# Moving the query normalisation and transposition of the cross-attention ahead of the first key group, on PE, ScalarE, VectorE and their shared semaphores

A Trainium2 kernel in raw Bass, reviewed for correctness before it was run.

## The reference

~~~python
import numpy as np
import jax
import jax.numpy as jnp
def _softmax(x, axis=-1):
    return jax.nn.softmax(x, axis=axis)
def _gelu(x):
    return jax.nn.gelu(x, approximate=True)
def _silu(x):
    return jax.nn.silu(x)
def _sigmoid(x):
    return jax.nn.sigmoid(x)
def _layernorm(x, axis=-1, eps=1e-05):
    m = jnp.mean(x, axis=axis, keepdims=True)
    v = jnp.var(x, axis=axis, keepdims=True)
    return (x - m) / jnp.sqrt(v + eps)
def _scatter_add(tgt, idx, src, axis=0):
    return tgt.at[idx].add(src)
def _segment_sum(src, seg, n):
    return jax.ops.segment_sum(src, seg, n)
kernel_name = 'mk_perceiver_d1_seqx_r8_101271'
def setup_inputs(seed: int=0):
    np.random.seed(seed)
    _w = jnp.asarray
    def _rec_inputs():
        import jax
        import jax.numpy as jnp
        _rk = jax.random.key(seed)
        x = -0.0003929 + 0.9999 * jax.random.normal(jax.random.fold_in(_rk, 1), (2, 128, 256), jnp.float32)
        _lenS = 128 - jax.random.randint(jax.random.fold_in(_rk, 7), (2,), 0, max(1, 128 // 4) + 1, jnp.int32)
        _lenS2 = 2048 - jax.random.randint(jax.random.fold_in(_rk, 8), (2,), 0, max(1, 2048 // 4) + 1, jnp.int32)
        _ctx_2048P = jax.random.normal(jax.random.fold_in(_rk, 11), (2, 16, 256), jnp.float32)
        _ctx_2048c = jax.random.dirichlet(jax.random.fold_in(_rk, 511), 0.3 * jnp.ones((16,), jnp.float32), (2, 2048))
        _ctx_2048t = jnp.einsum('bsk,bkd->bsd', _ctx_2048c, _ctx_2048P)
        _ctx_2048t = _ctx_2048t * jax.lax.rsqrt(jnp.mean(jnp.square(_ctx_2048t)) + 1e-12) * 0.953939
        ctx_2048 = -0.000514642 + 1.00011 * (_ctx_2048t + 0.3 * jax.random.normal(jax.random.fold_in(_rk, 611), (2, 2048, 256), jnp.float32))
        return (x, ctx_2048)
    x, ctx_2048 = _rec_inputs()
    def _L0_xattn_setup():
        import jax, jax.numpy as jnp
        import numpy as np
        DIM = 256
        NHEADS = 32
        HEAD_DIM = DIM // NHEADS
        EPS = 1e-06
        def _rmsnorm(t):
            return t * jax.lax.rsqrt(jnp.mean(t * t, axis=-1, keepdims=True) + EPS)
        key = jax.random.key(seed)
        kx, kc, kq, kk, kv = jax.random.split(key, 5)
        x = jax.random.normal(kx, (2, 512, DIM), dtype=jnp.float32)
        context = jax.random.normal(kc, (2, 64, DIM), dtype=jnp.float32)
        std = 0.02
        Wq = jax.random.normal(kq, (DIM, DIM), dtype=jnp.float32) * std
        Wk = jax.random.normal(kk, (DIM, DIM), dtype=jnp.float32) * std
        Wv = jax.random.normal(kv, (DIM, DIM), dtype=jnp.float32) * std
        return {'x': x, 'context': context, 'Wq': Wq, 'Wk': Wk, 'Wv': Wv}
    _L0_xattn_all = _L0_xattn_setup()
    _L0_xattn_in = {k: v for k, v in _L0_xattn_all.items() if k in ('Wq', 'Wk', 'Wv')}
    del _L0_xattn_all
    def _L0_attn_setup():
        import jax, jax.numpy as jnp
        import numpy as np
        EMB = 256
        HEADS = 16
        key = jax.random.key(seed)
        k_x, k_wqkv, k_bqkv, k_wo, k_bo = jax.random.split(key, 5)
        B, S, E = (2, 256, EMB)
        x = jax.random.normal(k_x, (B, S, E), dtype=jnp.float32)
        W_qkv = jax.random.normal(k_wqkv, (E, 3 * E), dtype=jnp.float32) * 0.02
        b_qkv = jax.random.normal(k_bqkv, (3 * E,), dtype=jnp.float32) * 0.02
        W_out = jax.random.normal(k_wo, (E, E), dtype=jnp.float32) * 0.02
        b_out = jax.random.normal(k_bo, (E,), dtype=jnp.float32) * 0.02
        return {'x': x, 'W_qkv': W_qkv, 'b_qkv': b_qkv, 'W_out': W_out, 'b_out': b_out}
    _L0_attn_all = _L0_attn_setup()
    _L0_attn_in = {k: v for k, v in _L0_attn_all.items() if k in ('W_qkv', 'b_qkv', 'W_out', 'b_out')}
    del _L0_attn_all
    def _L0_ffn_setup():
        import jax, jax.numpy as jnp
        import numpy as np
        HIDDEN = 256
        FFN = 176
        N_EXPERTS = 64
        TOP_K = 6
        N_SHARED = 2
        SHARED_FFN = FFN * N_SHARED
        ROUTED_SCALING = 1.0
        EPS = 1e-20
        def _moe_forward(x, gate_w, w_gate_up, w_down, ws_gate_up, ws_down):
            T = x.shape[0]
            logits = jnp.einsum('th,eh->te', x.astype(jnp.float32), gate_w.astype(jnp.float32))
            scores = jax.nn.softmax(logits, axis=-1)
            topk_w, topk_ids = jax.lax.top_k(scores, TOP_K)
            topk_w = topk_w / (jnp.sum(topk_w, axis=-1, keepdims=True) + EPS)
            topk_w = topk_w * ROUTED_SCALING
            comb = jnp.zeros((T, N_EXPERTS), dtype=x.dtype)
            comb = comb.at[jnp.arange(T)[:, None], topk_ids].add(topk_w.astype(x.dtype))
            gu = jnp.einsum('th,efh->tef', x, w_gate_up)
            g, u = (gu[..., :FFN], gu[..., FFN:])
            act = jax.nn.silu(g) * u
            act = act * comb[:, :, None]
            routed = jnp.einsum('tef,ehf->th', act, w_down)
            sgu = jnp.einsum('th,fh->tf', x, ws_gate_up)
            sg, su = (sgu[..., :SHARED_FFN], sgu[..., SHARED_FFN:])
            shared = jnp.einsum('tf,hf->th', jax.nn.silu(sg) * su, ws_down)
            return routed + shared
        key = jax.random.key(seed)
        k0, k1, k2, k3, k4, k5 = jax.random.split(key, 6)
        hidden_states = jax.random.normal(k0, (1, 32, HIDDEN), dtype=jnp.float32)
        gate_w = jax.random.normal(k1, (N_EXPERTS, HIDDEN), dtype=jnp.float32) * 0.05
        w_gate_up = jax.random.normal(k2, (N_EXPERTS, 2 * FFN, HIDDEN), dtype=jnp.float32) * 0.02
        w_down = jax.random.normal(k3, (N_EXPERTS, HIDDEN, FFN), dtype=jnp.float32) * 0.02
        ws_gate_up = jax.random.normal(k4, (2 * SHARED_FFN, HIDDEN), dtype=jnp.float32) * 0.02
        ws_down = jax.random.normal(k5, (HIDDEN, SHARED_FFN), dtype=jnp.float32) * 0.02
        return {'hidden_states': hidden_states, 'gate_w': gate_w, 'w_gate_up': w_gate_up, 'w_down': w_down, 'ws_gate_up': ws_gate_up, 'ws_down': ws_down}
    _L0_ffn_all = _L0_ffn_setup()
    _L0_ffn_in = {k: v for k, v in _L0_ffn_all.items() if k in ('gate_w', 'w_gate_up', 'w_down', 'ws_gate_up', 'ws_down')}
    del _L0_ffn_all
    return {'x': x, 'ctx_2048': ctx_2048, 'L0_xattn_Wq': _L0_xattn_in['Wq'], 'L0_xattn_Wk': _L0_xattn_in['Wk'], 'L0_xattn_Wv': _L0_xattn_in['Wv'], 'L0_attn_W_qkv': _L0_attn_in['W_qkv'], 'L0_attn_b_qkv': _L0_attn_in['b_qkv'], 'L0_attn_W_out': _L0_attn_in['W_out'], 'L0_attn_b_out': _L0_attn_in['b_out'], 'L0_ffn_gate_w': _L0_ffn_in['gate_w'], 'L0_ffn_w_gate_up': _L0_ffn_in['w_gate_up'], 'L0_ffn_w_down': _L0_ffn_in['w_down'], 'L0_ffn_ws_gate_up': _L0_ffn_in['ws_gate_up'], 'L0_ffn_ws_down': _L0_ffn_in['ws_down']}
def reference(x, ctx_2048, L0_xattn_Wq, L0_xattn_Wk, L0_xattn_Wv, L0_attn_W_qkv, L0_attn_b_qkv, L0_attn_W_out, L0_attn_b_out, L0_ffn_gate_w, L0_ffn_w_gate_up, L0_ffn_w_down, L0_ffn_ws_gate_up, L0_ffn_ws_down):
    import jax
    import jax.numpy as jnp
    def _L0_xattn_ref(x, context, Wq, Wk, Wv):
        import jax, jax.numpy as jnp
        import numpy as np
        DIM = 256
        NHEADS = 32
        HEAD_DIM = DIM // NHEADS
        EPS = 1e-06
        def _rmsnorm(t):
            return t * jax.lax.rsqrt(jnp.mean(t * t, axis=-1, keepdims=True) + EPS)
        b, n, _ = x.shape
        m = context.shape[1]
        q = x @ Wq.T
        k_raw = context @ Wk.T
        v_raw = context @ Wv.T
        q = q.reshape(b, n, NHEADS, HEAD_DIM).transpose(0, 2, 1, 3)
        kv = jnp.concatenate([k_raw, v_raw], axis=-1)
        kv = kv.reshape(b, m, NHEADS, HEAD_DIM, 2)
        k = kv[..., 0].transpose(0, 2, 1, 3)
        v = kv[..., 1].transpose(0, 2, 1, 3)
        q = _rmsnorm(q)
        k = _rmsnorm(k)
        scale = HEAD_DIM ** (-0.5)
        scores = jnp.einsum('bhnd,bhmd->bhnm', q, k) * scale
        attn = jax.nn.softmax(scores, axis=-1)
        out = jnp.einsum('bhnm,bhmd->bhnd', attn, v)
        return out.transpose(0, 2, 1, 3).reshape(b, n, NHEADS * HEAD_DIM)
    def _L0_attn_ref(x, W_qkv, b_qkv, W_out, b_out):
        import jax, jax.numpy as jnp
        import numpy as np
        EMB = 256
        HEADS = 16
        B, S, E = x.shape
        H = HEADS
        dh = E // H
        qkv = x @ W_qkv + b_qkv
        qkv = qkv.reshape(B, S, H, 3 * dh).transpose(0, 2, 1, 3)
        q, k, v = jnp.split(qkv, 3, axis=-1)
        q = q / jnp.asarray(dh, q.dtype) ** 0.5
        scores = jnp.einsum('bhqd,bhkd->bhqk', q, k)
        weights = jax.nn.softmax(scores, axis=-1)
        attn = jnp.einsum('bhqk,bhkd->bhqd', weights, v)
        attn = attn.transpose(0, 2, 1, 3).reshape(B, S, E)
        return attn @ W_out + b_out
    def _L0_ffn_ref(hidden_states, gate_w, w_gate_up, w_down, ws_gate_up, ws_down):
        import jax, jax.numpy as jnp
        import numpy as np
        HIDDEN = 256
        FFN = 176
        N_EXPERTS = 64
        TOP_K = 6
        N_SHARED = 2
        SHARED_FFN = FFN * N_SHARED
        ROUTED_SCALING = 1.0
        EPS = 1e-20
        def _moe_forward(x, gate_w, w_gate_up, w_down, ws_gate_up, ws_down):
            T = x.shape[0]
            logits = jnp.einsum('th,eh->te', x.astype(jnp.float32), gate_w.astype(jnp.float32))
            scores = jax.nn.softmax(logits, axis=-1)
            topk_w, topk_ids = jax.lax.top_k(scores, TOP_K)
            topk_w = topk_w / (jnp.sum(topk_w, axis=-1, keepdims=True) + EPS)
            topk_w = topk_w * ROUTED_SCALING
            comb = jnp.zeros((T, N_EXPERTS), dtype=x.dtype)
            comb = comb.at[jnp.arange(T)[:, None], topk_ids].add(topk_w.astype(x.dtype))
            gu = jnp.einsum('th,efh->tef', x, w_gate_up)
            g, u = (gu[..., :FFN], gu[..., FFN:])
            act = jax.nn.silu(g) * u
            act = act * comb[:, :, None]
            routed = jnp.einsum('tef,ehf->th', act, w_down)
            sgu = jnp.einsum('th,fh->tf', x, ws_gate_up)
            sg, su = (sgu[..., :SHARED_FFN], sgu[..., SHARED_FFN:])
            shared = jnp.einsum('tf,hf->th', jax.nn.silu(sg) * su, ws_down)
            return routed + shared
        B, S, H = hidden_states.shape
        x = hidden_states.reshape(-1, H)
        out = _moe_forward(x, gate_w, w_gate_up, w_down, ws_gate_up, ws_down)
        return out.reshape(B, S, H)
    x = x + _L0_xattn_ref(_layernorm(x, axis=-1), ctx_2048, L0_xattn_Wq, L0_xattn_Wk, L0_xattn_Wv)
    x = x + _L0_attn_ref(_layernorm(x, axis=-1), L0_attn_W_qkv, L0_attn_b_qkv, L0_attn_W_out, L0_attn_b_out)
    x = x + _L0_ffn_ref(_layernorm(x, axis=-1), L0_ffn_gate_w, L0_ffn_w_gate_up, L0_ffn_w_down, L0_ffn_ws_gate_up, L0_ffn_ws_down)
    return x
_drawn_inputs = setup_inputs
def setup_inputs(seed=0):
    import zlib
    import numpy as np
    out = dict(_drawn_inputs(seed))
    spreads = {}
    factors = {'L0_attn_W_qkv': 2.924,
     'L0_attn_b_qkv': 8.0,
     'L0_attn_W_out': 2.696,
     'L0_attn_b_out': 2.956,
     'L0_ffn_gate_w': 7.936,
     'L0_ffn_w_gate_up': 6.595,
     'L0_ffn_w_down': 6.671,
     'L0_ffn_ws_gate_up': 2.882,
     'L0_ffn_ws_down': 2.871}
    for name, (base, spread) in spreads.items():
        noise = np.random.default_rng([zlib.crc32(name.encode()), seed]).standard_normal(out[name].shape)
        drawn = base * np.exp(spread * noise) if base else spread * noise
        out[name] = jnp.asarray(drawn.astype(out[name].dtype))
    for name, factor in factors.items():
        out[name] = (out[name] * factor).astype(out[name].dtype)
    return out
~~~

## The kernel before

This version passed the check below.

Parts that the change does not touch are left out, as marked.

~~~python
from contextlib import ExitStack
import concourse.bass as bass
from concourse import mybir
P = 128
B = 2
D = 256
KT = D // P
TOK = B * P
CTX = 2048
XH, XD = 32, 8
NG = XH // 4
CHUNKS = B * CTX // P
GRP = 4
GROUPS = CHUNKS // GRP
CPB = CTX // P
PAIRS = CPB // 2
VW = XD + 1
SH, SD = 16, 16
SQ = SH // 4
SVW = SD + 1
E, FFN, TOPK = 64, 176, 6
ROUTED_TILES = E * FFN // P
SHARED_TILES = 3
TILES = ROUTED_TILES + SHARED_TILES
TILE_W = 2 * KT * P + D
SLOTS = 4
LN_EPS, RMS_EPS, TOPK_EPS = 1e-5, 1e-6, 1e-20
QK_UP = 64.0
KBD_DVE = 5
AV_DOWN = 2.0 ** -6
COMB_UP = 1024.0
W_UP = 64.0
X_UP = 16.0
ACT_UP = 16.0
CTX_UP = 16.0
WKV_UP = 64.0
SEED = 0.68 * 2.0 ** -65
ALU = mybir.AluOpType
ACT = mybir.ActivationFunctionType
AX = mybir.AxisListType.X
# ... lines 41 to 43 left out
UNITS = [(0, 0), (0, 1)]
# ... lines 45 to 47 left out
class Steps:
    def __init__(self, eng, sem):
        self.eng, self.sem, self.base, self.n = eng, sem, 0, 0
    def __call__(self, ins):
        ins.then_inc(self.sem, 1)
        self.n += 1
    def wait(self):
        self.eng.wait_ge(self.sem, self.base + self.n)
    def wait_older(self, younger):
        self.eng.wait_ge(self.sem, self.base + self.n - younger)
    def then(self, ins):
        self(ins)
        self.wait()
    def enter(self, i, first, per_turn):
        self.start, self.per = self.base + self.n, per_turn
# ... lines 63 to 66 left out
def perceiver(nc, x, ctxT, wq, wkv, wqk, wsv, bqk, bv, wout, bout, gate, moe, out):
    with ExitStack() as stack:
        def sb(name, shape, dt=F32):
            return stack.enter_context(nc.sbuf_tensor(name, shape, dt))
        def ps(name, shape, dt=F32):
            return stack.enter_context(nc.psum_tensor(name, shape, dt))
        def sem(name):
            return stack.enter_context(nc.semaphore(name))
# ... lines 75 to 111 left out
        HALVES = ((0, 0), (0, 1), (1, 0))
# ... lines 113 to 192 left out
        def _(sp):
# ... lines 194 to 199 left out
            load_ctx(1, 1)
            for dst, src in ((wqk_sb[:, :, :, :], wqk), (wsv_sb[:, :, :], wsv), (bqk_sb[:, :], bqk), (bv_sb[:, :], bv.partition_broadcast(P)),
                             (wout_sb[:, :, :], wout), (bout_sb[:, :], bout.partition_broadcast(P)), (gate_sb[:, :, :], gate)):
                sp.dma_start(dst, src).then_inc(attn_in, 16)
            with sp.Fori(0, GROUPS // 2 - 1) as i:
                for slot in range(2):
                    sp.wait_ge(ctx_lo, 2 * i + slot + 1)
                    load_ctx(slot, 2 * i + 2 + slot)
            def load_tile(slot, t):
                sp.dma_start(ring[:, slot, :], moe[t, :, :]).then_inc(moe_in[slot], 16)
            sp.wait_ge(av_ready, 2 * NG)
            for t in range(SLOTS):
                load_tile(t, t)
# ... lines 213 to 225 left out
        def _(pool):
            nc.gpsimd.memset(ident[:, :], 0.0).then_inc(ident_zero, 1)
            pool.wait_ge(ident_zero, 1)
            nc.gpsimd.affine_select(out=ident[:, :], in_=ident[:, :], compare_op=ALU.not_equal, fill=1.0, base=0,
                                    pattern=[[-1, P]], channel_multiplier=1).then_inc(ident_done, 1)
            nc.gpsimd.memset(v_all[:, :, :, :].rearrange("p g c (h d) -> p (g c h) d", d=VW)[:, :, XD:VW],
                             1.0).then_inc(ident_done, 1)
            nc.gpsimd.memset(own_rows[:, :], 1.0).then_inc(own_done, 1)
# ... lines 234 to 237 left out
            nc.gpsimd.affine_select(out=own_rows[:, :], in_=own_rows[:, :], compare_op=ALU.is_ge, fill=0.0,
                                    base=SD - 1, pattern=[[SD, P // SD]], channel_multiplier=-1).then_inc(own_done, 1)
            pool.wait_ge(av_taken, 2 * NG)
            nc.gpsimd.memset(onehot[0:E, :], 1.0).then_inc(onehot_step, 1)
            pool.wait_ge(onehot_step, 1)
# ... lines 243 to 245 left out
            nc.gpsimd.affine_select(out=onehot[0:E, :], in_=onehot[0:E, :], compare_op=ALU.is_ge, fill=0.0,
                                    base=FFN - 1, pattern=[[-1, E * FFN]],
                                    channel_multiplier=FFN).then_inc(onehot_step, 1)
        @block.tensor
        def _(pe):
            def turn_h(n, src, ready, turned):
                pe.wait_ge(ready, n)
                for kt in range(KT):
                    for b in range(B):
                        last = nc.tensor.transpose(sc[0][:, (kt * B + b) * P:(kt * B + b + 1) * P],
                                                   src[:, b, kt * P:(kt + 1) * P], ident[:, :])
                last.then_inc(turned, 1)
            def rows(bank, b, w, width, at):
                o = bank[:, at:at + width]
                for kt in range(KT):
                    last = nc.tensor.matmul(o, hT[:, kt, b * P:(b + 1) * P], w[:, kt, :],
                                            start=(kt == 0), stop=(kt == KT - 1))
                return last
            def project(slot, grp, c):
                if c == 0:
                    pe.wait_ge(ctx_lo, grp + 1)
                if not (isinstance(grp, int) and grp == 0 and c < 2):
                    pe.wait_ge(kv_taken, grp * GRP + c - 1)
                for kt in range(KT):
                    for n, (ch, wh) in enumerate(HALVES):
                        at = kt * GRP * P + c * P
                        last = nc.tensor.matmul(pj[c % 2][:, :], ctx_hl[:, slot, ch, at:at + P], wkv_hl[:, wh, kt, :],
                                                start=(kt == 0 and n == 0), stop=(kt == KT - 1 and n == 2))
                last.then_inc(kv_ready, 1)
            def turn_keys(slot, grp, c):
                if c == 0:
                    pe.wait_ge(normed, grp + 1)
                if isinstance(grp, int) and grp == 1 and c < 2:
                    pe.wait_ge(q_taken, c + 1)
                elif not (isinstance(grp, int) and grp == 0 and c < 2):
                    pe.wait_ge(turn_free, grp * GRP + c - 1)
                dst = (turn_bank, av)[c % 2][:, :].bitcast(F16)
                for g in range(NG):
                    src = k32[:, slot, c * XH + 4 * g:c * XH + 4 * g + 4, :].rearrange("p h r -> p (h r)")
                    last = nc.tensor.transpose(dst[:, g * P:(g + 1) * P], src, ident_h[:, :])
                last.then_inc(turned, 1)
            def keep_warm(n):
                for _ in range(n):
                    nc.tensor.matmul(sc[1][:, 512:512 + P], ident[:, :], ident[:, :], start=True, stop=True)
            pe.wait_ge(ident_done, 1)
            keep_warm(16)
            pe.wait_ge(wkv_lo, 1)
            for c in range(GRP):
                project(0, 0, c)
            turn_h(1, h, h_ready, hT_turned)
            for c in range(2):
                project(1, 1, c)
            pe.wait_ge(hT_ready, 1)
            pe.wait_ge(wq_in, 16)
            for b in range(B):
                last = rows(sc[1], b, wq_sb, D, at=b * D)
            last.then_inc(q_ready, 1)
            for c in range(2, GRP):
                project(1, 1, c)
            def turn_queries():
                pe.wait_ge(q_normed, 1)
                for b in range(B):
                    pe.wait_ge(turn_free, GRP - 1 + b)
                    dst = (turn_bank, av)[b][:, :].bitcast(F16)
                    for g in range(NG):
                        src = q32[:, b * XH + 4 * g:b * XH + 4 * g + 4, :].rearrange("p h r -> p (h r)")
                        last = nc.tensor.transpose(dst[:, g * P:(g + 1) * P], src, ident_h[:, :])
                    last.then_inc(q_turned, 1)
            def project_and_turn(i):
                for slot in range(2):
                    for c in range(GRP):
                        project(slot, 2 * i + slot, c)
                        turn_keys(slot, 2 * i + slot - 2, c)
                    if isinstance(i, int) and slot == 0:
                        turn_queries()
            project_and_turn(1)
            with pe.Fori(2, GROUPS // 2) as i:
                project_and_turn(i)
            def scores(slot, cp):
                for half in range(2):
                    c = 2 * cp + half
                    last = nc.tensor.matmul(sc[cp % 2][:, half * 512:(half + 1) * 512],
                                            k_stage[:, slot, c * P:(c + 1) * P], q_stage[:, slot, :],
                                            start=True, stop=True)
                last.then_inc(scores_ready, 1)
            def weigh(slot, cp):
                for two in range(2):
                    for half in range(2):
                        j = 2 * two + half
                        last = nc.tensor.matmul(
                            pj[slot][32 * j:32 * j + 2 * VW, 0:2 * P],
                            v_stage[:, slot, 2 * cp + half, two * 2 * VW:(two + 1) * 2 * VW],
                            probs[:, cp % 4, half * 512 + two * 256:half * 512 + (two + 1) * 256],
                            start=(cp == 0), stop=(cp == PAIRS - 1), tile_position=(0, 32 * j), skip_group_check=True)
                if cp == PAIRS - 1:
                    last.then_inc(av_ready, 1)
            def unit(n, slot, more=True, turn=None):
                for cp in range(PAIRS):
                    pe.wait_ge(probs_ready, PAIRS * n + cp + 1)
                    if cp + 2 < PAIRS:
                        scores(slot, cp + 2)
                    elif more:
                        if cp + 2 == PAIRS:
                            pe.wait_ge(staged, n + 2)
                        scores(1 - slot, cp + 2 - PAIRS)
                    weigh(slot, cp)
                    if turn is not None and cp < GRP:
                        turn_keys(turn % 2, turn, cp)
            def merge(b):
                for g in range(NG):
                    n = UNITS.index((b, g))
                    pe.wait_ge(av_taken, n + 1)
                    for ab in range(2):
                        for half in range(2):
                            last = nc.tensor.matmul(
                                (turn_bank, av)[b][:, (2 * g + ab) * 2 * VW:(2 * g + ab + 1) * 2 * VW],
                                av_hl[:, n, half, ab * P:(ab + 1) * P],
                                pick[:, ab, :, :].rearrange("p t d -> p (t d)"), start=(half == 0), stop=(half == 1))
                last.then_inc(merged, 1)
            pe.wait_ge(kv_taken, CHUNKS)
# ... lines 366 to 368 left out
            scores(0, 1)
            unit(0, 0, turn=GROUPS - 2)
            unit(1, 1, turn=GROUPS - 1)
            with pe.Fori(1, NG - 1) as i:
                for slot in range(2):
                    unit(2 * i + slot, slot)
            unit(2 * NG - 2, 0)
            merge(0)
            unit(2 * NG - 1, 1, more=False)
            merge(1)
            keep_warm(18)
# ... lines 380 to 382 left out
            for qk in (1, 0):
                for half in range(KT):
                    for kt in range(KT):
                        last = nc.tensor.matmul(sc[1][:, qk * 512 + half * TOK:qk * 512 + (half + 1) * TOK],
                                                wqk_sb[:, kt, KT * qk + half, :], hT[:, kt, :],
                                                start=(kt == 0), stop=(kt == KT - 1))
                last.then_inc(qkv_ready, 1)
# ... lines 390 to 392 left out
            def self_scores(u):
                b, s = u // SQ, u % SQ
                if u >= 4:
                    pe.wait_ge(s_shifted, u - 3)
                nc.tensor.matmul(sc[u // 2 % 2][:, u % 2 * 512:(u % 2 + 1) * 512],
                                 qT[:, s // 2, b * P:(b + 1) * P],
                                 kbd[:, b, s // 2, s % 2 * 4:s % 2 * 4 + 4, :].rearrange("p j n -> p (j n)"),
# ... lines 400 to 441 left out
            def up(s, t, routed=True):
# ... lines 443 to 445 left out
                for gu in range(2):
                    for kt in range(KT):
                        at = (gu * KT + kt) * P
                        for n, (wh, xh) in enumerate(HALVES):
                            last = nc.tensor.matmul(bank[:, gu * TOK:(gu + 1) * TOK], w_hl[:, slot, wh, at:at + P],
                                                    xT_hl[:, xh, kt, :], start=(kt == 0 and n == 0),
                                                    stop=(kt == KT - 1 and n == len(HALVES) - 1))
                if routed:
                    if not (isinstance(t, int) and t < 2):
                        pe.wait_ge(weighed, t - 1)
                    last = nc.tensor.matmul((turn_bank, av)[s % 2][:, 0:TOK], onehot[:, bass.ts(t - SHARED_TILES, P)],
                                            combT[:, :], start=True, stop=True)
                last.then_inc(up_ready, 1)
            def down(s, t):
                slot = s % SLOTS
                pe.wait_ge(alo_ready, t + 1)
                for b in range(B):
                    for n, (ah, wh) in enumerate(HALVES):
                        last = nc.tensor.matmul(pj[b][:, 0:D], act_hl[:, slot, ah, b * P:(b + 1) * P],
                                                w_hl[:, slot, wh, 2 * KT * P:TILE_W],
                                                start=(isinstance(t, int) and t == 0 and n == 0),
                                                stop=(isinstance(t, int) and t == TILES - 1 and n == len(HALVES) - 1),
                                                skip_group_check=True)
                last.then_inc(down_done, 1)
# ... lines 470 to 473 left out
            for b in range(B):
                last = nc.tensor.transpose(av[:, :].bitcast(F16)[:, b * P:(b + 1) * P],
                                           comb_hl[:, b, :, :].rearrange("p t e -> p (t e)"), ident_h[:, :])
            last.then_inc(comb_turned, 1)
            pe.wait_ge(combT_ready, 1)
# ... lines 479 to 493 left out
        def _(act):
            def take_kv(slot, grp, c):
                act.wait_ge(kv_ready, grp * GRP + c + 1)
                if c == 0 and not (isinstance(grp, int) and grp < 2):
                    act.wait_ge(normed, grp - 1)
                src, down = pj[c % 2], 1.0 / (CTX_UP * WKV_UP)
                nc.scalar.activation(ksq[:, slot, c * D:(c + 1) * D], src[:, 0:D], ACT.Square, scale=down)
                nc.scalar.activation(kraw[:, slot, c * D:(c + 1) * D], src[:, 0:D], ACT.Copy, scale=down)
                dst = v_all[:, :, bass.ds(grp * GRP + c, 1), :].rearrange(
                    "p g c (h d) -> p g (c h) d", h=4)[:, :, :, 0:XD]
                nc.scalar.activation(dst, src[:, D:2 * D].rearrange("p (g h d) -> p g h d", g=NG, h=4),
                                     ACT.Copy, scale=down).then_inc(kv_taken, 1)
            def take_keys(grp, c):
                act.wait_ge(turned, grp * GRP + c + 1)
                src = (turn_bank, av)[c % 2][:, :].bitcast(F16).rearrange("p (g n) -> p g n", g=NG)
                nc.scalar.activation(kT[:, :, bass.ts(grp * GRP + c, P)], src, ACT.Copy).then_inc(turn_free, 1)
            def roots(nth, n):
                act.wait_ge(sums_ready, nth)
                nc.scalar.activation(rs_x[:, 0:n], rs_h[:, 0:n], ACT.Sqrt, scale=1.0 / XD,
                                     bias=rms_eps).then_inc(roots_ready, 1)
            act.wait_ge(eps_set, 2)
            nc.scalar.activation(root_out, ln_eps, ACT.Sqrt)
            act.wait_ge(wkv_in, 16)
            nc.scalar.activation(wkv_hl[:, 0, :, :], wkv_sb[:, :, :], ACT.Copy, scale=WKV_UP).then_inc(wkv_hi, 1)
            act.wait_ge(ctx_in[0], 16)
            nc.scalar.activation(ctx_hl[:, 0, 0, :], ctx_in_sb[:, 0, :, :].rearrange("p k n -> p (k n)"), ACT.Copy,
                                 scale=CTX_UP).then_inc(ctx_hi, 1)
            act.wait_ge(sums_ready, 1)
            nc.scalar.activation(rs_x[:, 0:B], mv[:, :, 1], ACT.Sqrt, bias=ln_eps).then_inc(roots_ready, 1)
            act.wait_ge(ident_done, 2)
            for c in range(GRP):
                take_kv(0, 0, c)
            for c in range(2):
                take_kv(1, 1, c)
            act.wait_ge(q_ready, 1)
            nc.scalar.activation(q_sq, sc[1][:, 0:B * D], ACT.Square)
            nc.scalar.activation(q_raw, sc[1][:, 0:B * D], ACT.Copy).then_inc(q_out, 1)
            roots(2, GRP * XH)
            take_kv(1, 1, 2)
            take_kv(1, 1, 3)
            def take_queries(b):
                act.wait_ge(q_turned, b + 1)
                src = (turn_bank, av)[b][:, :].bitcast(F16).rearrange("p (g n) -> p g n", g=NG)
                nc.scalar.activation(q_all[:, :, b, :], src, ACT.Copy).then_inc(q_taken, 1)
            def take_both(i):
                for slot in range(2):
                    for c in range(GRP):
                        take_kv(slot, 2 * i + slot, c)
                        take_keys(2 * i + slot - 2, c)
                        if isinstance(i, int) and slot == 0 and c == 0:
                            roots(3, B * XH)
                        if isinstance(i, int) and slot == 0 and c == GRP - 1:
                            for b in range(B):
                                take_queries(b)
                        if c == (GRP - 1 if isinstance(i, int) and slot == 0 else 0):
                            roots(2 * i + slot + 2, GRP * XH)
            take_both(1)
            with act.Fori(2, GROUPS // 2) as i:
                take_both(i)
            roots(GROUPS + 2, GRP * XH)
            def exp_unit(n, turned_grp=None):
                for cp in range(PAIRS):
                    act.wait_ge(scores_ready, PAIRS * n + cp + 1)
                    nc.scalar.activation(probs[:, cp % 4, :], sc[cp % 2][:, :], ACT.Exp,
                                         scale=XD ** -0.5 / QK_UP ** 2).then_inc(probs_ready, 1)
                    if turned_grp is not None and 1 <= cp <= GRP:
                        take_keys(turned_grp, cp - 1)
            exp_unit(0, turned_grp=GROUPS - 2)
            exp_unit(1, turned_grp=GROUPS - 1)
            with act.Fori(1, NG) as i:
                for slot in range(2):
                    exp_unit(2 * i + slot)
            def split_hi(s, t, loads):
                slot = s % SLOTS
                act.wait_ge(moe_in[slot], loads)
                if not (isinstance(t, int) and t < SLOTS):
                    act.wait_ge(down_done, t - SLOTS + 1)
                nc.scalar.activation(w_hl[:, slot, 0, :], ring[:, slot, :], ACT.Copy, scale=W_UP).then_inc(whi_ready, 1)
            act.wait_ge(av_taken, 2 * NG)
            for t in range(SHARED_TILES):
                split_hi(t, t, 16)
            act.wait_ge(qkv_ready, 1)
            for half in range(KT):
                last = nc.scalar.activation(kTs[:, half, :], sc[1][:, 512 + half * TOK:512 + (half + 1) * TOK],
                                            ACT.Identity, bias=bqk_sb[:, KT + half:KT + half + 1])
            last.then_inc(kT_plain, 1)
            act.wait_ge(kT_plain, 1)
# ... lines 581 to 601 left out
            def silu(s, t):
                act.wait_ge(up_ready, t + 1)
                if not (isinstance(t, int) and t < 2):
                    act.wait_ge(weighed, t - 1)
                slot = s % SLOTS
# ... lines 607 to 627 left out
        def _(dve):
            step = Steps(dve, dve_step)
            v = nc.vector
            def newton_by_column(n):
# ... lines 632 to 636 left out
                for _ in range(3):
                    for c in range(n):
                        step(v.scalar_tensor_tensor(out=t_[:, c:c + 1], in0=y_[:, c:c + 1], scalar=h_[:, c:c + 1],
                                                    in1=y_[:, c:c + 1], op0=ALU.mult, op1=ALU.mult))
                    step.wait()
                    step.then(v.scalar_tensor_tensor(out=y_, in0=t_, scalar=1.5, in1=y_, op0=ALU.add, op1=ALU.mult))
            def layernorm(batches=range(B), first=False):
                b0, n = batches[0], len(batches)
                for b in batches:
                    step(v.bn_stats(stats[:, b, :], xres[:, b, :]))
                step.wait()
                if first:
                    for b in batches:
# ... lines 650 to 652 left out
                    step.then(v.reciprocal(rs_y[:, 0:B], rs_x[:, 0:B]))
                else:
                    for b in batches:
                        step(v.bn_aggr(mv[:, b, :], stats[:, b, :]))
                    step.wait()
                    step.then(v.tensor_scalar(rs_x[:, 0:n], mv[:, b0:b0 + n, 1], LN_EPS, None, ALU.add))
                    newton_by_column(n)
# ... lines 660 to 664 left out
            def take_hT(n, turned, ready):
                dve.wait_ge(turned, n)
                v.tensor_copy(hT[:, :, :].rearrange("p k t -> p (k t)"), sc[0][:, 0:512]).then_inc(ready, 1)
            def ask_roots(sq, heads):
                v.tensor_reduce(rs_h[:, 0:heads], sq.rearrange("p (h d) -> p h d", d=XD), AX,
                                ALU.add).then_inc(sums_ready, 1)
            def normalise(nth, raw, hi_lo, heads, lo_at):
                dve.wait_ge(roots_ready, nth)
                step.then(v.reciprocal(rs_y[:, 0:heads], rs_x[:, 0:heads]))
                n3 = kn[:, 0:heads * XD].rearrange("p (h d) -> p h d", d=XD)
                raw3 = raw.rearrange("p (h d) -> p h d", d=XD)
                parts = [slice(n * heads // 2, (n + 1) * heads // 2) for n in range(2)]
                for n, hs in enumerate(parts):
                    step(v.scalar_tensor_tensor(out=n3[:, hs, :], in0=raw3[:, hs, :], scalar=QK_UP,
                                                in1=rs_y[:, hs].unsqueeze(2).broadcast_to([P, heads // 2, XD]),
                                                op0=ALU.mult, op1=ALU.mult))
                for hs in parts:
                    step.wait_older(1)
                    step(v.tensor_copy(hi_lo[:, hs, 0:XD], n3[:, hs, :]))
                for hs in parts:
                    step.wait_older(1)
                    step(v.tensor_tensor(hi_lo[:, hs, lo_at:lo_at + XD], n3[:, hs, :], hi_lo[:, hs, 0:XD],
                                         ALU.subtract))
                return parts
            def may_split(slot, grp, loads):
                dve.wait_ge(ctx_in[slot], loads)
                if not (isinstance(grp, int) and grp < 2):
                    dve.wait_ge(kv_ready, GRP * (grp - 1))
            def split_ctx_hi(slot):
                src = ctx_in_sb[:, slot, :, :].rearrange("p k n -> p (k n)")
                step(v.tensor_scalar(ctx_hl[:, slot, 0, :], src, CTX_UP, None, ALU.mult))
            def split_ctx_lo(slot):
                src = ctx_in_sb[:, slot, :, :].rearrange("p k n -> p (k n)")
                v.scalar_tensor_tensor(out=ctx_hl[:, slot, 1, :], in0=src, scalar=CTX_UP, in1=ctx_hl[:, slot, 0, :],
                                       op0=ALU.mult, op1=ALU.subtract).then_inc(ctx_lo, 1)
            v.memset(ln_eps, LN_EPS).then_inc(eps_set, 1)
            v.memset(rms_eps, RMS_EPS).then_inc(eps_set, 1)
            dve.wait_ge(ident_done, 1)
            step(v.tensor_copy(ident_h[:, :], ident[:, :]))
            idv = ident[:, :].rearrange("p (t half n) -> p t half n", t=2, half=2)
            for ab in range(2):
                step(v.tensor_tensor(pick[:, ab, :, :], idv[:, :, 0, ab * VW:(ab + 1) * VW],
                                     idv[:, :, 1, ab * VW:(ab + 1) * VW], ALU.add))
            dve.wait_ge(wkv_hi, 1)
            v.scalar_tensor_tensor(out=wkv_hl[:, 1, :, :].rearrange("p k n -> p (k n)"),
                                   in0=wkv_sb[:, :, :].rearrange("p k n -> p (k n)"), scalar=WKV_UP,
                                   in1=wkv_hl[:, 0, :, :].rearrange("p k n -> p (k n)"),
                                   op0=ALU.mult, op1=ALU.subtract).then_inc(wkv_lo, 1)
            dve.wait_ge(ctx_hi, 1)
            split_ctx_lo(0)
            dve.wait_ge(x_in, 16)
            layernorm(first=True)
            may_split(1, 1, 16)
            split_ctx_hi(1)
            step.wait()
            split_ctx_lo(1)
            take_hT(1, hT_turned, hT_ready)
            may_split(0, 2, 32)
            split_ctx_hi(0)
            step.wait()
            split_ctx_lo(0)
            def ask_key_roots(slot, grp):
                dve.wait_ge(kv_taken, GRP * grp + GRP)
                ask_roots(ksq[:, slot, :], GRP * XH)
            def normalise_keys(slot, grp):
                if grp >= 2:
                    dve.wait_ge(turned, GRP * grp - GRP)
                for hs in normalise(grp + 3 if grp else 2, kraw[:, slot, :], k32[:, slot, :, :], GRP * XH, XD):
                    step.wait_older(1)
                    last = v.tensor_copy(k32[:, slot, hs, 2 * XD:], k32[:, slot, hs, 0:2 * XD])
                    if hs.stop < GRP * XH:
                        step(last)
                last.then_inc(normed, 1)
            def stage(slot, b, g):
                v.tensor_copy(k_stage[:, slot, :], kT[:, bass.ds(g, 1), b * CTX:(b + 1) * CTX].rearrange(
                    "p g n -> p (g n)"))
                v.tensor_copy(v_stage[:, slot, :, :].rearrange("p c n -> p (c n)"),
                              v_all[:, bass.ds(g, 1), b * CPB:(b + 1) * CPB, :].rearrange("p g c n -> p (g c n)"))
                for j in range(4):
                    rows = slice(32 * j, 32 * j + 32)
                    last = v.tensor_copy(q_stage[rows, slot, j * P:(j + 1) * P],
                                         q_all[rows, bass.ds(g, 1), b, :].rearrange("p g n -> p (g n)"))
                last.then_inc(staged, 1)
            def prepare_queries():
                dve.wait_ge(q_out, 1)
                ask_roots(q_sq, B * XH)
                normalise(3, q_raw, q32, B * XH, 2 * XD)
                step.wait()
                q_halves = q32.rearrange("p h (half two d) -> p h half two d", half=2, two=2)
                v.tensor_copy(q_halves[:, :, :, 1, :], q_halves[:, :, :, 0, :]).then_inc(q_normed, 1)
                step(v.memset(q_stage[:, :, :], 0.0))
            for grp in range(GROUPS):
                if 1 < grp < GROUPS - 2:
                    may_split(grp % 2, grp + 2, 16 * (1 + (grp + 2) // 2))
                    split_ctx_hi(grp % 2)
                ask_key_roots(grp % 2, grp)
                if 1 < grp < GROUPS - 2:
                    step.wait()
                    split_ctx_lo(grp % 2)
                if grp == GROUPS - 2:
                    dve.wait_ge(q_taken, B)
                    dve.wait_ge(turn_free, CPB)
                    stage(0, *UNITS[0])
                if grp == GROUPS - 1:
                    for b in range(B):
                        last = v.memset(pj[b][:, :], 0.0)
                    last.then_inc(sums_cleared, 1)
                normalise_keys(grp % 2, grp)
                if grp == 0:
                    may_split(1, 3, 32)
                    split_ctx_hi(1)
                    step.wait()
                    split_ctx_lo(1)
                    prepare_queries()
            stage(1, *UNITS[1])
            def take_av(n, slot):
                dve.wait_ge(av_ready, n + 1)
                src, to = pj[slot][:, 0:2 * P], av_hl[:, bass.ds(n, 1), :, :]
                hi, lo = (to[:, :, half, :].rearrange("p u n -> p (u n)") for half in range(2))
                step.then(v.tensor_scalar(hi, src, AV_DOWN, None, ALU.mult))
                v.scalar_tensor_tensor(out=lo, in0=src, scalar=AV_DOWN, in1=hi, op0=ALU.mult,
                                       op1=ALU.subtract).then_inc(av_taken, 1)
            dve.wait_ge(turn_free, CHUNKS)
            with dve.Fori(0, NG - 2) as i:
                step.enter(i, 0, B)
                take_av(2 * i, 0)
                stage(0, 1, i)
                take_av(2 * i + 1, 1)
                stage(1, 0, i + 2)
            step.leave(NG - 2)
            for n in range(2 * NG - 4, 2 * NG - 2):
                take_av(n, n % 2)
                stage(n % 2, *UNITS[n + 2])
            take_av(2 * NG - 2, 0)
            for b in range(B):
                if b == B - 1:
                    take_av(2 * NG - 1, 1)
                dve.wait_ge(merged, b + 1)
                got = (turn_bank, av)[b][:, 0:XH * VW].rearrange("p (g ab t d) -> p g t ab d", g=NG, ab=2, t=2)
                rec = srec[:, b, :].rearrange("p (g t ab) -> p g t ab", g=NG, t=2)
                step.then(v.reciprocal(rec, got[:, :, :, :, XD]))
                new = h[:, b, :].rearrange("p (g t ab d) -> p g t ab d", g=NG, t=2, ab=2)
                for ab in range(2):
                    step(v.tensor_tensor(new[:, :, :, ab, :], got[:, :, :, ab, 0:XD],
                                         rec[:, :, :, ab].unsqueeze(3).broadcast_to([P, NG, 2, XD]), ALU.mult))
                step.wait()
                step.then(v.tensor_tensor(xres[:, b, :], xres[:, b, :], h[:, b, :], ALU.add))
                layernorm(range(b, b + 1))
# ... lines 813 to 830 left out
            dve.wait_ge(qkv_ready, 2)
            for half in range(KT):
                last = v.tensor_scalar(qT[:, half, :], sc[1][:, half * TOK:(half + 1) * TOK],
                                       bqk_sb[:, half:half + 1], SD ** -0.5, ALU.add, ALU.mult)
            last.then_inc(qT_ready, 1)
            dve.wait_ge(qkv_ready, 3)
# ... lines 837 to 839 left out
            for u in range(B * SQ):
                dve.wait_ge(s_ready, u + 1)
                src = sc[u // 2 % 2][:, u % 2 * 512:(u % 2 + 1) * 512].rearrange("p (h n) -> p h n", h=4)
                top = smax[:, u % 2 * 4:u % 2 * 4 + 4]
                step.then(v.tensor_reduce(top, src, AX, ALU.max))
                if u >= 2:
                    dve.wait_ge(s_exp, u - 1)
                v.tensor_tensor(ssub[:, u % 2, :].rearrange("p (h n) -> p h n", h=4), src,
                                top.unsqueeze(2).broadcast_to([P, 4, P]), ALU.subtract).then_inc(s_shifted, 1)
            for b in range(B):
                dve.wait_ge(o_ready, SQ * (b + 1))
                got = (turn_bank, av)[b][:, 0:SH * SVW].rearrange("p (h d) -> p h d", d=SVW)
                step.then(v.reciprocal(srec[:, b, 0:SH], got[:, :, SD]))
                last = v.tensor_tensor(h[:, b, :].rearrange("p (h d) -> p h d", d=SD), got[:, :, 0:SD],
# ... lines 854 to 882 left out
            for b in range(B):
                step(v.max(top8[:, b, :], ppad[:, b, :]))
            step.wait()
            step.then(v.tensor_copy(topk[:, :, 0:TOPK], top8[:, :, 0:TOPK]))
            step(v.tensor_reduce(part, topk[:, :, 0:TOPK], AX, ALU.add))
            for b in range(B):
                step(v.match_replace(out=prep[:, b, :], in_to_replace=topk[:, b, :], in_values=ppad[:, b, :],
                                     imm_value=-3.0))
            step.wait()
            step(v.tensor_scalar(part, part, TOPK_EPS, 1.0 / COMB_UP, ALU.add, ALU.mult))
            step.then(v.tensor_tensor(prep[:, :, 0:E], p_in, prep[:, :, 0:E], ALU.not_equal))
# ... lines 894 to 899 left out
            dve.wait_ge(comb_turned, 1)
            v.tensor_copy(combT[:, :], av[:, :].bitcast(F16)[:, 0:TOK]).then_inc(combT_ready, 1)
            def gate_up(s, t, routed=True):
                slot = s % SLOTS
# ... lines 904 to 942 left out
def kernel(**inputs):
# ... lines 944 to 979 left out
    args = [nc.dram_tensor(f"{n}_dram", arrays[n].shape, F32, kind="ExternalInput").ap() for n in order]
    out = nc.dram_tensor("out_dram", (P, B, D), F32, kind="ExternalOutput").ap()
# ... lines 982 to 985 left out
~~~

## The change

The queries are now normalised, transposed and copied to `q_all` before any key group, so they no longer interrupt the first project-and-turn pass. PE turns both query blocks straight after projecting group 1, while `turn_bank` and `av` are still unused. The numbered root requests are renumbered: queries take 2 and key group `grp` takes `grp + 3`. The context split for group 3 joins the ordinary loop pattern, and the special cases in `take_both`, `project_and_turn` and the DVE group loop go away.

~~~diff
--- before.py
+++ after.py
@@ -274,11 +274,11 @@
                 last.then_inc(kv_ready, 1)
             def turn_keys(slot, grp, c):
                 if c == 0:
                     pe.wait_ge(normed, grp + 1)
-                if isinstance(grp, int) and grp == 1 and c < 2:
+                if isinstance(grp, int) and grp == 0 and c < 2:
                     pe.wait_ge(q_taken, c + 1)
-                elif not (isinstance(grp, int) and grp == 0 and c < 2):
+                else:
                     pe.wait_ge(turn_free, grp * GRP + c - 1)
                 dst = (turn_bank, av)[c % 2][:, :].bitcast(F16)
                 for g in range(NG):
                     src = k32[:, slot, c * XH + 4 * g:c * XH + 4 * g + 4, :].rearrange("p h r -> p (h r)")
@@ -301,24 +301,20 @@
                 last = rows(sc[1], b, wq_sb, D, at=b * D)
             last.then_inc(q_ready, 1)
             for c in range(2, GRP):
                 project(1, 1, c)
-            def turn_queries():
-                pe.wait_ge(q_normed, 1)
-                for b in range(B):
-                    pe.wait_ge(turn_free, GRP - 1 + b)
-                    dst = (turn_bank, av)[b][:, :].bitcast(F16)
-                    for g in range(NG):
-                        src = q32[:, b * XH + 4 * g:b * XH + 4 * g + 4, :].rearrange("p h r -> p (h r)")
-                        last = nc.tensor.transpose(dst[:, g * P:(g + 1) * P], src, ident_h[:, :])
-                    last.then_inc(q_turned, 1)
+            pe.wait_ge(q_normed, 1)
+            for b in range(B):
+                dst = (turn_bank, av)[b][:, :].bitcast(F16)
+                for g in range(NG):
+                    src = q32[:, b * XH + 4 * g:b * XH + 4 * g + 4, :].rearrange("p h r -> p (h r)")
+                    last = nc.tensor.transpose(dst[:, g * P:(g + 1) * P], src, ident_h[:, :])
+                last.then_inc(q_turned, 1)
             def project_and_turn(i):
                 for slot in range(2):
                     for c in range(GRP):
                         project(slot, 2 * i + slot, c)
                         turn_keys(slot, 2 * i + slot - 2, c)
-                    if isinstance(i, int) and slot == 0:
-                        turn_queries()
             project_and_turn(1)
             with pe.Fori(2, GROUPS // 2) as i:
                 project_and_turn(i)
             def scores(slot, cp):
@@ -527,26 +523,24 @@
                 take_kv(1, 1, c)
             act.wait_ge(q_ready, 1)
             nc.scalar.activation(q_sq, sc[1][:, 0:B * D], ACT.Square)
             nc.scalar.activation(q_raw, sc[1][:, 0:B * D], ACT.Copy).then_inc(q_out, 1)
-            roots(2, GRP * XH)
             take_kv(1, 1, 2)
+            roots(2, B * XH)
             take_kv(1, 1, 3)
             def take_queries(b):
                 act.wait_ge(q_turned, b + 1)
                 src = (turn_bank, av)[b][:, :].bitcast(F16).rearrange("p (g n) -> p g n", g=NG)
                 nc.scalar.activation(q_all[:, :, b, :], src, ACT.Copy).then_inc(q_taken, 1)
+            take_queries(0)
+            roots(3, GRP * XH)
+            take_queries(1)
             def take_both(i):
                 for slot in range(2):
                     for c in range(GRP):
                         take_kv(slot, 2 * i + slot, c)
                         take_keys(2 * i + slot - 2, c)
-                        if isinstance(i, int) and slot == 0 and c == 0:
-                            roots(3, B * XH)
-                        if isinstance(i, int) and slot == 0 and c == GRP - 1:
-                            for b in range(B):
-                                take_queries(b)
-                        if c == (GRP - 1 if isinstance(i, int) and slot == 0 else 0):
+                        if c == 0:
                             roots(2 * i + slot + 2, GRP * XH)
             take_both(1)
             with act.Fori(2, GROUPS // 2) as i:
                 take_both(i)
@@ -722,15 +716,22 @@
             may_split(0, 2, 32)
             split_ctx_hi(0)
             step.wait()
             split_ctx_lo(0)
+            dve.wait_ge(q_out, 1)
+            ask_roots(q_sq, B * XH)
+            normalise(2, q_raw, q32, B * XH, 2 * XD)
+            step.wait()
+            q_halves = q32.rearrange("p h (half two d) -> p h half two d", half=2, two=2)
+            v.tensor_copy(q_halves[:, :, :, 1, :], q_halves[:, :, :, 0, :]).then_inc(q_normed, 1)
+            step(v.memset(q_stage[:, :, :], 0.0))
             def ask_key_roots(slot, grp):
                 dve.wait_ge(kv_taken, GRP * grp + GRP)
                 ask_roots(ksq[:, slot, :], GRP * XH)
             def normalise_keys(slot, grp):
                 if grp >= 2:
                     dve.wait_ge(turned, GRP * grp - GRP)
-                for hs in normalise(grp + 3 if grp else 2, kraw[:, slot, :], k32[:, slot, :, :], GRP * XH, XD):
+                for hs in normalise(grp + 3, kraw[:, slot, :], k32[:, slot, :, :], GRP * XH, XD):
                     step.wait_older(1)
                     last = v.tensor_copy(k32[:, slot, hs, 2 * XD:], k32[:, slot, hs, 0:2 * XD])
                     if hs.stop < GRP * XH:
                         step(last)
@@ -744,22 +745,14 @@
                     rows = slice(32 * j, 32 * j + 32)
                     last = v.tensor_copy(q_stage[rows, slot, j * P:(j + 1) * P],
                                          q_all[rows, bass.ds(g, 1), b, :].rearrange("p g n -> p (g n)"))
                 last.then_inc(staged, 1)
-            def prepare_queries():
-                dve.wait_ge(q_out, 1)
-                ask_roots(q_sq, B * XH)
-                normalise(3, q_raw, q32, B * XH, 2 * XD)
-                step.wait()
-                q_halves = q32.rearrange("p h (half two d) -> p h half two d", half=2, two=2)
-                v.tensor_copy(q_halves[:, :, :, 1, :], q_halves[:, :, :, 0, :]).then_inc(q_normed, 1)
-                step(v.memset(q_stage[:, :, :], 0.0))
             for grp in range(GROUPS):
-                if 1 < grp < GROUPS - 2:
+                if 0 < grp < GROUPS - 2:
                     may_split(grp % 2, grp + 2, 16 * (1 + (grp + 2) // 2))
                     split_ctx_hi(grp % 2)
                 ask_key_roots(grp % 2, grp)
-                if 1 < grp < GROUPS - 2:
+                if 0 < grp < GROUPS - 2:
                     step.wait()
                     split_ctx_lo(grp % 2)
                 if grp == GROUPS - 2:
                     dve.wait_ge(q_taken, B)
@@ -769,14 +762,8 @@
                     for b in range(B):
                         last = v.memset(pj[b][:, :], 0.0)
                     last.then_inc(sums_cleared, 1)
                 normalise_keys(grp % 2, grp)
-                if grp == 0:
-                    may_split(1, 3, 32)
-                    split_ctx_hi(1)
-                    step.wait()
-                    split_ctx_lo(1)
-                    prepare_queries()
             stage(1, *UNITS[1])
             def take_av(n, slot):
                 dve.wait_ge(av_ready, n + 1)
                 src, to = pj[slot][:, 0:2 * P], av_hl[:, bass.ds(n, 1), :, :]
~~~

## The check

The check is the build for the chip, then a run in the instruction-level simulator with its race detector on. The run must end, and the outputs must be finite and agree with the reference within bounds. The ways it can end:

A. it passes
B. a data race: two accesses to the same memory (SBUF, PSUM or DRAM) that nothing orders, a PSUM bank conflict among them
C. a semaphore race: a wait that different increments can meet, or an increment or clear that is not ordered with a wait and can change what the wait sees
D. deadlock or hang: instructions wait on each other for ever, whether the build finds the cycle, the simulator stops, or the run times out
E. NaN or inf turns up in an output or on the way
F. wrong values: finite, but they differ from the reference by more than the check allows
G. a read of memory that was never written or still holds another tile's data, or an access out of bounds
H. the build refuses the kernel: no space, an operand or instruction that the hardware rules do not allow, or a check of the builder such as low-precision accumulation
I. the chip stops the program with an error

## The review, before the run

**Root handshake (`sums_ready` / `roots_ready`).** This is the riskiest renumbering.
- DVE increments `sums_ready` in the order layernorm 1, queries 2, then groups 0 to 7 as 3 to 10.
- ACT serves `roots(2, B * XH)`, `roots(3, GRP * XH)`, then `roots(2 * i + slot + 2, …)` for i = 1..3, which is 4 to 9, and finally `roots(GROUPS + 2, …)`, which is 10.
- DVE waits with `normalise(2, q_raw, …)` and `normalise(grp + 3, …)`. Numbers and widths (64 heads, then 128) agree everywhere.
- `rs_h` is rewritten only after DVE has waited for the previous `roots_ready`. `rs_x` is rewritten by ACT only after a `sums_ready` that follows the awaited `reciprocal`.

**Turn banks.** Query block 0 goes to `turn_bank` and block 1 to `av`, with no wait. In the earlier version group 0's first two key turns also went there with no wait, so nothing older lives in them.
- Group 0 keys c = 0, 1 now wait `q_taken, c + 1`, which is ACT's read of the same bank.
- c = 2, 3 wait `turn_free` 1 and 2, the reads of chunks 0 and 1.
- Group 1 waits 3, 4, 5, 6, and the symbolic groups follow the same `grp * GRP + c - 1`.
- ACT reads `turn_bank` while PE writes `av`. These are different banks, so the collision rule of the Trainium skill's "PSUM — Partial Sum Buffer" page is respected.

**Deadlock trace.**
- ACT reaches `roots(2)` after `take_kv(1, 1, 2)`, which needs `kv_ready` 7. PE issues that after `kv_taken` 5, and ACT has already passed 6.
- DVE asks for the query roots after `q_out` and after the group 2 split (`ctx_in[0]` 32, `kv_ready` 4). Neither depends on `roots(2)`.
- PE then waits `q_normed`. Its projections of chunks 2 and 3 of group 1 are already issued, so `take_kv(1, 1, 3)` gets `kv_ready` 8.
- `take_queries(0)` needs only `q_turned` 1. `roots(3)` needs `sums_ready` 3, which DVE posts after `kv_taken` 4.
- `take_queries(1)` then frees `av` for PE's second key turn.
- In `take_both(1)`, `roots(4)` now sits at c == 0. DVE must post sum 4 after `may_split(1, 3, 32)` (`kv_ready` 8) and `kv_taken` 8. Both hold before ACT enters, so no cycle forms.
- `roots(5)` needs `kv_taken` 12 and `kv_ready` 12, both done in slot 0. From there the order matches the earlier version.

**Context slots.** For grp = 1 the loop gives `16 * (1 + 3 // 2)` = 32, the same load count as the removed special case. `kv_ready >= 8` means PE has finished with slot 1. `split_ctx_lo(1)` makes `ctx_lo` 4, which PE needs for `project(1, 3, 0)` and SP needs for group 5. No step between them waits on either.

**Query buffers.** `q_sq`, `q_raw` and `q32` look like views of other memory whose definitions are not shown.
- `q_sq` and `q_raw` are written where they were before and die earlier.
- `q32` is written earlier, after `q_out`, so only an alias live in that window could break.
- `ksq` and `kraw` slot 0 are ruled out because ACT could refill them after `normed` 1 in the passing version. `k32` slot 1 is ruled out because group 1 overwrote it there without waiting for the query turn. `k32` slot 0 held group 0's keys.
- `wq_sb` and `hT` are dead by `q_ready`. Later users of `hT` come after `q_taken`.

**Same-engine order on DVE.** `normalise` orders its passes with `wait_older(1)`. `step.wait()` precedes the `q_halves` copy, which carries `q_normed`. Group 0's `step.then(reciprocal)` waits for the `q_stage` memset. `ident_h` was awaited long before `q_normed`, so PE's query transposes read it in order.

**Safe.** `stage(0, …)` still waits `q_taken, B`. k32 reuse still waits `turned`. `kv_taken`, `pj` and `sc` traffic is unchanged. The arithmetic and layout of queries and keys are the same. No caller of the removed helpers is visible.

The place that deserves the least trust is the unseen backing memory of `q32`.

A 93%, B 2%, C 1%, D 2%, E 0.3%, F 1%, G 0.4%, H 0.2%, I 0.1%

Forecast: A

## The result

The version passed the check.

## Which parts matter

Each of these was run through the same check:

- the change without its part at lines 305 to 320 (from `def turn_queries():`) of the kernel before: deadlocked ("DeadlockException: Deadlock detected! / simulate(): machine quiescent with 20 timeline(s) still parked — deadlock: /   core 0 I-1652: parked on SemWait { wait: SyncWait { sync_type: semaphore, id: 122, ant_name: Some("q_turned"), wait_mode: sem_ge_imm, wait_value: Some(1), wait_reg: None }, receive_overhead_ns: 8 }")
- the change without its part at lines 543 to 726 (from `if isinstance(i, int) and slot == 0 and c == 0:`) of the kernel before: deadlocked ("DeadlockException: Deadlock detected! / simulate(): machine quiescent with 52 timeline(s) still parked — deadlock: /   core 0 I-1650: parked on SemWait { wait: SyncWait { sync_type: semaphore, id: 122, ant_name: Some("q_turned"), wait_mode: sem_ge_imm, wait_value: Some(1), wait_reg: None }, receive_overhead_ns: 8 }")
- the change without its part at lines 732 to 757 (from `for hs in normalise(grp + 3 if grp else 2, kraw[:, slot, :], k32[:, sl`) of the kernel before: failed with a data race ("RaceCondition: Single-core race (core 0) / WRITE(rs_x) without proper synchronization with prior op READ(rs_x) which is DVE instruction #31, but this WRITE is only synchronized with DVE instructions through #30. / Prior Instruction I-2298 : DVE Reciprocal wait:S[roots_ready]>=2 out=[dt.float32@rs_y_set:[[128, 128], [1, 128]]] in=[dt.float32@rs_x_set:[[128, 128], [1, 128]]]  update:S[dve_step]++1")

## Why

The change moves the query path and renumbers the handshakes around it. It holds because PE, ScalarE (`act`) and VectorE (`dve`) were all moved together. The three runs with a part left out show what happens when they are not.

**Root numbers.** DVE asks in the order layernorm, queries, then groups 0 to 7, so `sums_ready` reaches 1, 2 and then 3 to 10. ACT answers with `roots(2, B * XH)`, `roots(3, GRP * XH)`, then 4 to 9 in `take_both` and 10 at the end. DVE waits with `normalise(2, q_raw, …)` and `normalise(grp + 3, …)`.

One run kept `normalise(grp + 3 if grp else 2, …)`. Group 0 then waited for 2, which the queries had already reached. The report names a Reciprocal with "wait:S[roots_ready]>=2" over 128 elements. Two reciprocals wait for 2 in that variant, but the queries' is B * XH = 64 wide, so this one is group 0's at GRP * XH = 128.

The write it races is best explained as ACT's Sqrt in `roots(3, GRP * XH)`. That Sqrt waits only for the `tensor_reduce` just before the reciprocal, which fits "through #30". In the full change the reciprocal waits for 3, which that Sqrt itself posts.

**Where PE turns the queries.** ACT runs `take_queries(0)` before `roots(3, GRP * XH)` and before `take_both(1)`. One run left PE's `turn_queries()` in its old place, after slot 0 of `project_and_turn(1)`. In code order PE meets `turn_keys(0, 0, 0)` first, which waits for `normed` 1. That is posted by DVE's group 0, which waits for `roots_ready` 3. ACT's `roots(3, …)` stands behind `take_queries(0)`, which waits for `q_turned` 1, and PE posts that only later. The tool text shows ACT's end of the ring, `q_turned` at 1; the rest is traced from the code.

**Who posts `q_normed`.** Another run left out the part from the old `take_both` conditions to the new DVE query block. `prepare_queries` was still removed, so no line shown posted `q_normed`. PE stops before the query transposes and ACT at `q_turned` 1, as printed. That run never reaches `take_both`, so it does not test the conditions there.

**Turn banks.** The queries are first into `turn_bank` and `av`, so they need no wait. Group 0's first two key turns now wait for `q_taken, c + 1`, ACT's read of the same bank. Later turns wait for `turn_free` at `grp * GRP + c - 1`. Leaving both conditions as they were would leave group 0's `c == 1` with no wait, and PE could write `av` under ACT's read in `take_queries(1)`. Its `c == 0` turn would still stand behind `take_queries(0)`, through `normed` 1 and ACT's `roots(3, …)`. Not run.

**Context split for group 3.** The loop at `grp` 1 gives 16 * (1 + 3 // 2) = 32 loads and `kv_ready` 8, as the removed case did. The race run's range also takes in the first of the two guards, but its report concerns `rs_x`, so it settles nothing about the guards.

**Not settled.** The runs show that three parts are needed; only the passing run speaks for the whole. The turn bank waits, the guards and the `take_both` root order were not isolated. The memory behind `q32`, `q_raw` and `q_sq` is defined in lines left out.

## On a chip

The pass shows order and values in the simulator; no chip run is shown, and nothing shows whether the move saves time. The code orders each new PSUM reuse and each changed cross-engine handoff shown by a semaphore. The Trainium skill's "PSUM — Partial Sum Buffer" page says that engines meeting on one bank and quadrant raise an error and corrupt data, so the chip depends on those waits just as the simulator does.

## The review in hindsight

The forecast was right. The deciding step was the table of root requests against waits, numbers and widths together. The run that kept the old group 0 number raced on `rs_x`, exactly where the review began. Its deadlock trace also used the dependencies on which the other two runs stopped: `q_normed`, `q_turned`, and `roots(3)` standing behind `take_queries(0)`.

One step was wrong, though harmless. The review ruled out `k32` slot 1 as the memory of `q32` "because group 1 overwrote it there without waiting for the query turn". It did wait, through ACT. In the earlier `take_both`, slot 0 at `c == GRP - 1` ran `take_queries` for both batches and only then `roots(4, …)`, and group 1's writes follow DVE's wait for `roots_ready` 4. So that alias was possible.

The missing argument is that the new order keeps the same chain: `take_queries(1)` comes before `take_both(1)` and its `roots(4, …)`. The alias would therefore stay safe. Following the wait inside `normalise` back to ACT's program order would have shown both facts.

## What to carry to other kernels

When a request served by a counting semaphore is moved, list the requests, answers and waits on all engines in program order and match number and width. A wait left one too low can be met by the previous answer, and the reader can then run ahead of the writer, as the `rs_x` race shows. Move the producer, the turn and the consumer of a value together: moving only some of them gave a ring in one run and a post that never came in another. Before calling two accesses unordered, follow waits through the third engine as well.
